# A change to a kernel

A Trainium2 kernel in raw Bass for eight cores. Each change is traced through the code before it is run; then its result is given, and at the end why.

## The inputs

From the reference program:

~~~python
kernel_name = 'mk_adaln_d1_jaxref_r8_4d2b70'
~~~

The reference program's inputs, by name, type and shape, before any split over the cores:

~~~text
L0_attn_x: float32 [8, 512, 128]
L0_attn_Wqkv: float32 [384, 128]
L0_attn_Wg: float32 [16, 128]
L0_attn_bg: float32 [16]
L0_attn_Wb: float32 [16, 128]
L0_attn_bb: float32 [16]
L0_attn_Wout: float32 [128, 128]
L0_ffn_norm1_w: float32 [128]
L0_ffn_norm2_w: float32 [128]
L0_ffn_wq: float32 [128, 128]
L0_ffn_wk: float32 [128, 128]
L0_ffn_wv: float32 [128, 128]
L0_ffn_wo: float32 [128, 128]
L0_ffn_router_w: float32 [128, 8]
L0_ffn_sh_gate: float32 [128, 256]
L0_ffn_sh_up: float32 [128, 256]
L0_ffn_sh_down: float32 [256, 128]
L0_ffn_e_gate: float32 [8, 128, 256]
L0_ffn_e_up: float32 [8, 128, 256]
L0_ffn_e_down: float32 [8, 256, 128]
L0_c: float32 [8, 128]
L0_wmod: float32 [128, 768]
~~~

## The kernel

This version passes the check below. Parts that the changes do not touch are left out, as marked.

~~~python
from contextlib import ExitStack
import concourse.bass as bass
from concourse import mybir
F32 = mybir.dt.float32
BF16 = mybir.dt.bfloat16
F32R = mybir.dt.float32r
ALU = mybir.AluOpType
ACT = mybir.ActivationFunctionType
AX = mybir.AxisListType.X
AXY = mybir.AxisListType.XY
P = 128
def adaln_block(nc, x, c, wmod, w_in, w_out, biases, w_attn, w_rout, norms, w_experts, out):
    T, D = x.shape
    H = (w_in.shape[1] - 3 * D) // 2
    DH = D // H
    NT = T // P
    E = w_rout.shape[1]
    FF = w_experts.shape[2] // 3
    NF = FF // P
    NE = E + 1
    LN_EPS, RMS_EPS, L2_EPS = 1e-5, 1e-6, 1e-12
    SCALE = float(DH) ** -0.5
    assert D == P and NT * P == T
    NSEG = P // H
    L = T // NSEG
    C = DH
    N = L // C
    R = 2 * DH
    HALF = N // 2
    PAIRED = 3
    PAIRED0 = 2
    WARM_START = 10
    WARM_H = 4
    WARM_TRANSFERS = 7
    WARM_SCORES = 1
    WARM_NORM = 4
    RHS_AT = 2
    NO = 4
    QPART = (0, 0, 0, 1, 1, 2)
    KPART = (0, 1, 2, 0, 1, 0)
    ROWS = DH * len(QPART)
    MROWS = 3
    NP = H // 2
    HT, TPH = T // 2, NT // 2
    NU = 2 * TPH
    PLACED = 2
    GP = 3
    GC = DH + 1
    NM = NE * NF
    LAG = 10
    NA = 8
    NGU = 4
    FIRST_WEIGHED = (3, 5)
    WPARTS = 2
    rows_dram = nc.dram_tensor("score_rows", [2, NP - PLACED, 2, DH, len(QPART), T], BF16, kind="Internal").ap()
    comb_dram = nc.dram_tensor("combine_rows", [2, TPH * E, P], F32, kind="Internal").ap()
    top = ExitStack()
    with top:
        def sem(name):
            return top.enter_context(nc.semaphore(name))
        def sb(name, shape, dt=F32, stack=top):
            return stack.enter_context(nc.sbuf_tensor(name, shape, dt))
        psum = top.enter_context(nc.psum_tensor("psum", [P, 8, 512], F32))
        def bank(i):
            return psum[:, i, :]
# ... lines 66 to 83 left out
        ones_rows = sb("ones_rows", [P, 1])
        v_ext = sb("v_ext", [P, NT, H, 32])
# ... lines 86 to 160 left out
        with ExitStack() as gdn:
            def gb(name, shape, dt=F32):
                return sb(name, shape, dt, gdn)
            c_col = gb("c_col", [P, 1])
# ... lines 165 to 172 left out
            PPS = sum(N * (C - j) * R for j in range(C))
# ... lines 174 to 201 left out
            TB = C * HALF * R * DH
# ... lines 203 to 207 left out
            SS, SD = (NSEG - 1) * DH * DH, (NSEG - 1) * D
# ... lines 209 to 211 left out
            sbd = tb1[:, 2 * SS + SD:2 * SS + 2 * SD].rearrange("p (s c) -> p s c", c=D)
            assert L * R + 2 * NSEG * D + T <= TB and 2 * SS + 2 * SD <= TB
            py = gb("py", [P, N, C, R])
            tr = gb("tr", [P, N, DH, DH])
            sprod = gb("sprod", [P, N, R, DH, DH + 1])
            sh = gb("sh", [P, N + 1, R, DH])
            rep = gb("rep", [P, NSEG, H, DH])
            head_mask = gb("head_mask", [P, H])
            row_mask = gb("row_mask", [P, DH])
            cprod = gb("cprod", [P, NSEG - 1, DH, DH + 1])
            start = gb("start", [P, NSEG, DH])
        ffn = top.enter_context(ExitStack())
        def fb(name, shape, dt=F32):
            return sb(name, shape, dt, ffn)
        qs = fb("qs", [P, NP, T], BF16)
        ks = fb("ks", [P, 2, NP, T], BF16)
        w_hi = fb("w_hi", [P, NE, 3 * FF], F32R)
        w_lo = fb("w_lo", [P, NE, 3 * FF], F32R)
        w_raw = fb("w_raw", [P, 2, 3 * FF])
        t512 = fb("t512", [P, NT, D])
        xf = fb("xf", [P, NT, D])
        xr = fb("xr", [P, NT, D])
        sums = fb("sums", [P, NT])
        rstd_f = fb("rstd_f", [P, NT])
        hTf = fb("hTf", [P, T])
        parts = fb("parts", [P, 2, 3, T], BF16)
        rest = fb("rest", [P, 2, T])
        negm = fb("negm", [P, 2, TPH, 2])
        mrest = fb("mrest", [P, 2, 2, TPH, 2])
        NX = 4
        mrows = fb("mrows", [P, 2, HT], BF16)
        ex = fb("ex", [P, NX, 2, 2 * HT])
        cb_first = fb("cb_first", [P, E, TPH, P])
        after = ex[:, :, :, :].rearrange("p b k t -> p (b k t)")
        SL = max(NGU * HT, 2 * 2 * HT)
        sl = after[:, 0:NGU * HT].rearrange("p (b t) -> p b t", t=HT)
        cb = (cb_first, after[:, SL:SL + E * HT].rearrange("p (e t n) -> p e t n", e=E, n=P))
        hid = ks[:, :, :, :].rearrange("p g j t -> p (g j t)").bitcast(F32).rearrange("p (b t) -> p b t", t=HT)
        NH = hid.shape[1]
        ct = fb("ct", [P, 2, HT])
        rc = fb("rc", [P, TPH, 2 * GP])
        ctx = fb("ctx", [P, NT, D])
        ctxT = fb("ctxT", [P, T])
        x3 = fb("x3", [P, NT, D])
        h2T = fb("h2T", [P, T])
        rt = fb("rt", [P, 5, TPH, E])
        r1 = fb("r1", [P, 8, TPH])
        comb = fb("comb", [P, TPH, E])
        combT = fb("combT", [TPH * E, P])
        h2_hi = fb("h2_hi", [P, T], F32R)
        h2_lo = fb("h2_lo", [P, T], F32R)
        act_hi = fb("act_hi", [P, NA, HT], F32R)
        act_lo = fb("act_lo", [P, NA, HT], F32R)
        dT = fb("dT", [P, T])
        s_ao = sem("attention1_out")
# ... lines 267 to 283 left out
        s_p3 = [sem(f"{name}_third_part") for name in "qk"]
        s_k0 = sem("first_keys_out_dve")
        s_v = sem("v_out")
        s_ring = sem("ring_units")
        s_rows_set = sem("score_rows_initialised")
        s_stored = [sem(f"{name}_parts_stored") for name in "qk"]
        s_spread = [sem(f"{name}_rows_loaded") for name in "qk"]
        s_rel_act = sem("ring_released_act")
        s_rel_dve = sem("ring_released_dve")
        s_beside = sem("maxima_beside_q")
# ... lines 294 to 327 left out
        NWA, NWF = 3, 3
        turns = [(h, p) for h in range(2) for p in range(NP)]
        NW = len(turns)
# ... lines 331 to 337 left out
        TAIL = (("context_rows", 1, 3), ("output_projection", 6, 4), ("residual", 6, 4), ("rms", 7, 6),
# ... lines 339 to 343 left out
        LAST_SLOT = max(at for _, at, _ in TAIL)
        FIRST_TAIL = (NP + 2) * NU + 4
        def tail_at(h, slot):
            return [(kind, h, 0) for kind, *at in TAIL if at[h] == slot]
# ... lines 348 to 371 left out
        def expert_steps():
# ... lines 373 to 378 left out
            for u in range(2 * NM + LAG):
# ... lines 380 to 398 left out
                if u - LAG == NM + 9:
                    steps.append(("block_out", 0, 0))
            return steps + [("down_out", 1, 0), ("block_out", 1, 0)]
        order = [("place_q", 0, 0), ("place_k", 0, 0)]
        for w in range(NW + 2):
            order += attention_window(w)
        left = [step for e in range(NE) for step in [("weights_high", e, 0)] + [("weights_low", e, i) for i in range(WPARTS)] if step not in order]
        order += left
        order += expert_steps()
        readers = {"place_q": (s_rel_act, "place_q"), "place_k": (s_rel_act, "place_k"), "maxima": (s_rel_act, "maxima"),
                   "scores": (s_rel_dve, "scores"), "context": (s_rel_dve, "context"),
                   "context_rows": (s_rel_act, "context_rows"), "output_projection": (s_rel_dve, "residual"),
                   "h2_rows": (s_rel_act, "h2_rows"), "logits": (s_rel_dve, "best_logit"),
                   "combine_rows": (s_rel_dve, "combine_out"), "block_out": (s_rel_dve, "block_out")}
        second_down = ("down", NM, 0)
        ring = [u for u in order if u[0] in readers or u == second_down]
        place_of = {u: i for i, u in enumerate(ring)}
        def released(u):
            reader, kind = readers[u[0]]
            until = order.index((kind, u[1], u[2])) + 1
            kinds = [k for r, k in readers.values() if r is reader]
            return reader, sum(1 + (s[0] == "place_k" and s[1] > 0) for s in order[:until] if s[0] in kinds)
        def ring_bank(u):
            return bank(place_of[u] % 3)
        def tiles(h):
            return range(h * TPH, (h + 1) * TPH)
        def half_of(h):
            return slice(h * HT, (h + 1) * HT)
        block = top.enter_context(nc.Block())
        @block.sync
        def _(sp):
            sp.dma_start(x_tok[:, :, :], x.rearrange("(t p) d -> p t d", p=P)).then_inc(s_x, 16)
            sp.dma_start(w_in_sb[:, :], w_in).then_inc(s_w, 16)
            sp.dma_start(bias_sb[:, :], biases).then_inc(s_w, 16)
            sp.dma_start(w_out_sb[:, :], w_out).then_inc(s_w, 16)
            sp.dma_start(w_attn_sb[:, :, :], w_attn).then_inc(s_wf, 16)
            sp.dma_start(w_rout_sb[:, :], w_rout).then_inc(s_wf, 16)
            sp.dma_start(norm_w[:, :], norms).then_inc(s_wf, 16)
            sp.wait_ge(s_oT, 1)
            for e in range(2):
                sp.dma_start(w_raw[:, e, :], w_experts[:, e, :]).then_inc(s_we[e], 16)
            def store(i, first, n, part, broadcast, ready, value):
                sp.wait_ge(ready, value)
                src = parts[PLACED * 2 * DH:P, i, part:part + 1, :] if broadcast else parts[PLACED * 2 * DH:P, i, part:part + n, :]
                if broadcast and n > 1:
                    src = src.broadcast_to([P - PLACED * 2 * DH, n, T])
                dst = rows_dram[i].rearrange("p g d r t -> (p g d) r t")
                sp.dma_start(dst[:, first:first + n, :], src).then_inc(s_stored[i], 16)
            store(0, 0, 3, 0, True, s_p1, 1)
            store(1, 5, 1, 0, True, s_p1, 2)
            store(0, 3, 2, 1, True, s_p2, 1)
            store(1, 3, 2, 0, False, s_p2, 2)
            store(0, 5, 1, 2, True, s_p3[0], 1)
            store(1, 0, 3, 0, False, s_p3[1], 1)
            sp.wait_ge(s_rows_set, 1)
            for i in range(2):
                sp.wait_ge(s_stored[i], 16 * 3)
                for g in range(2):
                    dst = (ks[:, g] if i else qs)[64 * g:64 * g + ROWS, PLACED:NP, :]
                    sp.dma_start(dst, rows_dram[i, :, g].rearrange("p d r t -> (d r) p t")).then_inc(s_spread[i], 16)
            for e in range(2, NE):
                sp.wait_ge(s_wlo, WPARTS * (e - 1))
                sp.dma_start(w_raw[:, e % 2, :], w_experts[:, e, :]).then_inc(s_we[e % 2], 16)
            for h in range(2):
                sp.wait_ge(s_cmT, h + 1)
                sp.dma_start(comb_dram[h], combT[:, :]).then_inc(s_cst, 16)
                sp.wait_ge(s_cst, 16 * (h + 1))
                if h:
                    sp.wait_ge(s_pv, 2 * NW)
                spread = comb_dram[h].rearrange("(t e) n -> e t n", e=E)
                per = E // 4
                for e in range(E):
                    sp.dma_start(cb[h][:, e], spread[e].partition_broadcast(P)).then_inc(s_cld[h][e // per], 16)
            for tt in range(NT):
                sp.wait_ge(s_fin, tt + 1)
                sp.dma_start(out[tt * P:(tt + 1) * P, :], x_tok[:, tt, :]).then_inc(s_st, 16)
            sp.wait_ge(s_st, 16 * NT)
            sp.wait_ge(s_cst, 32)
        @block.gpsimd
        def _(pool):
            done = [0]
            def link(ins):
                done[0] += 1
                ins.then_inc(s_pch, 1)
                pool.wait_ge(s_pch, done[0])
# ... lines 484 to 494 left out
            def root(s_from, value, src, small, dst, s_to):
                n = dst.shape[1]
                pool.wait_ge(s_from, value)
                link(pool.tensor_tensor(above[:, 0:n], src, eps_wide[:, small, 0:n], ALU.add))
                pool.tensor_tensor(dst, above[:, 0:n], minus_half[:, 0:n], ALU.pow).then_inc(s_to, 1)
            root(s_var, NT, mv[:, :, 1], 0, rstd[:, :], s_rstd)
# ... lines 501 to 534 left out
            link(pool.memset(place[:, :, :, :, :], 0.0))
            heads = ident[:, 0:PLACED * 2 * DH].rearrange("p (j g d) -> p j g d", g=2, d=DH)
            for i, plan in enumerate((QPART, KPART)):
                for r, part in enumerate(plan):
                    dst = place[:, i, part].rearrange("p j (g c) -> p j g c", g=2)[:, :, :, r:ROWS:len(QPART)]
                    pool.tensor_copy(dst, heads).then_inc(s_place, 1)
            pool.wait_ge(s_wz, 1)
# ... lines 542 to 544 left out
            for i in range(PAIRED):
                pool.wait_ge(s_tb, C + 2 * i + 2)
                pool.tensor_tensor(tb[:, 1, 2 * i], tb[:, 1, 2 * i], tb[:, 1, 2 * i + 1], ALU.add).then_inc(s_tb_pairs, 1)
            link(pool.memset(v_ext[:, :, :, :], 0.0))
            for j in range(GP):
                pool.memset(v_ext[:, :, :, :].rearrange("p t (j g) c -> p t j g c", g=2)[:, :, j:NP:GP, :, GC * j + DH], 1.0).then_inc(s_place, 1)
            pool.memset(mpad[:, :, :, :], 0.0).then_inc(s_place, 1)
            pool.wait_ge(s_place, 1 + GP + 2 * len(QPART))
            for n in range(1, N - 1):
                pool.wait_ge(s_py, 1 + n // HALF)
                pool.wait_ge(s_state, n)
                if n > NO:
                    pool.wait_ge(s_ops_step, n - NO)
                pool.tensor_tensor(oprod[:, n % NO], py[:, n, :, DH:R].unsqueeze(2).broadcast_to([P, C, R, DH]),
                                   sh[:, n].unsqueeze(1).broadcast_to([P, C, R, DH]), ALU.mult).then_inc(s_op, 1)
            pool.wait_ge(s_pps, 2)
            link(pool.memset(qs[:, PLACED:NP, :], 0.0))
            for g in range(2):
                own, other = slice(64 * g, 64 * (g + 1)), slice(64 * (1 - g), 64 * (2 - g))
                link(pool.memset(ks[own, g, PLACED:NP, :], 1.0))
                link(pool.memset(ks[other, g, :, :], 0.0))
            pool.sem_inc(s_rows_set, 1)
            root(s_var2, NT, mv[:, :, 1], 0, rstd[:, :], s_rstd2)
            root(s_rms, NT, sums[:, :], 1, rstd_f[:, :], s_rmss)
            def split_maxima(w):
                pool.wait_ge(*released(("scores", w, NU - 1)))
                if w >= 2:
                    pool.wait_ge(s_ring, place_of[("maxima", w - 2, 0)] + 1)
                hi, mid, lo = (mpad[:, w % 2].rearrange("p t (g c) -> p t g c", g=2)[:, :, :, ROWS + i] for i in range(MROWS))
                m, a, b = negm[:, w % 2], mrest[:, w % 2, 0], mrest[:, w % 2, 1]
                link(pool.tensor_copy(hi, m))
                link(pool.tensor_tensor(a, m, hi, ALU.subtract))
                link(pool.tensor_copy(mid, a))
                pool.tensor_tensor(lo, a, mid, ALU.subtract).then_inc(s_mpart, 1)
            def maxima_beside(w):
                h, p = turns[w]
                pool.wait_ge(*released(("maxima", w, 0)))
                if p >= PLACED:
                    pool.wait_ge(s_spread[0], 32)
                pool.tensor_tensor(qs[:, p, half_of(h)], mrows[:, w % 2, :], qs[:, p, half_of(h)], ALU.add).then_inc(s_beside, 1)
            def weights_low(e, i):
                pool.wait_ge(s_whi, e + 1)
                piece = slice(i * 3 * FF // WPARTS, (i + 1) * 3 * FF // WPARTS)
                pool.tensor_tensor(w_lo[:, e, piece], w_raw[:, e % 2, piece], w_hi[:, e, piece], ALU.subtract).then_inc(s_wlo, 1)
            def hidden_low(u):
                pool.wait_ge(s_ahi, u + 1)
                pool.tensor_tensor(act_lo[:, u % NA, :], hid[:, u % NH, :], act_hi[:, u % NA, :], ALU.subtract).then_inc(s_alo, 1)
            for kind, a, b in order:
                if kind == "split":
                    split_maxima(a)
# ... lines 595 to 598 left out
                elif kind == "rms_root":
                    mine = slice(a * TPH, (a + 1) * TPH)
                    root(s_rms2, (a + 1) * TPH, sums[:, mine], 1, rstd_f[:, mine], s_rms2s)
                elif kind == "difference_exp" and a == 1:
                    pool.wait_ge(s_dd, 2)
                    pool.tensor_tensor(r1[:, 5, :], e_base[:, 0:TPH], r1[:, 4, :], ALU.pow).then_inc(s_de, 1)
                elif kind == "block_residual":
                    mine = slice(a * TPH, (a + 1) * TPH)
                    pool.wait_ge(s_x3, (a + 1) * TPH)
                    link(pool.tensor_tensor(t512[:, mine, :], x3[:, mine, :], rows[:, 3, :].unsqueeze(1).broadcast_to([P, TPH, D]), ALU.mult))
                    pool.tensor_tensor(x_tok[:, mine, :], x_tok[:, mine, :], t512[:, mine, :], ALU.add).then_inc(s_y0, 1)
                elif kind == "hidden":
                    hidden_low(a)
        @block.scalar
        def _(act):
# ... lines 614 to 621 left out
            act.wait_ge(s_xnT, 1)
            act.activation(hT[:, :], bank(2), ACT.Identity, scale=scale_shift[:, 1:2], bias=scale_shift[:, 0:1]).then_inc(s_hT, 1)
            for g in (0, 2):
                act.wait_ge(s_proj, g + 1)
# ... lines 626 to 635 left out
            for i in range(2):
                act.activation(gl[:, i, :], bank(2)[:, i * L:(i + 1) * L], ACT.Sigmoid, bias=bias_sb[:, i:i + 1]).then_inc(s_gates_out, 1)
            act.wait_ge(s_ss, 1)
            act.activation(ss[:, :, :], ss[:, :, :], ACT.Sqrt).then_inc(s_norm, 1)
# ... lines 640 to 642 left out
            for f in range(2):
# ... lines 644 to 648 left out
                lo = 1 - f
                act.activation(tr[:, at + lo:at + HALF], src[:, lo:, DH:R, :], ACT.Copy).then_inc(s_tbo, 1)
                act.activation(sprod[:, at + lo:at + HALF, 0:DH, :, DH], src[:, lo:, 0:DH, :], ACT.Copy).then_inc(s_tbo, 1)
                act.wait_ge(s_pps, f + 1)
                act.activation(py[:, at:at + HALF].rearrange("p n i r -> p (n i r)"), bank(2 + f), ACT.Copy).then_inc(s_py, 1)
            act.wait_ge(s_ops_step, HALF - 1)
            act.activation(o16[:, 0:L // 2, :].rearrange("p t r -> p (t r)"), bank(4), ACT.Copy).then_inc(s_o16, 1)
# ... lines 656 to 660 left out
            def by_token_out(turn, g):
                act.wait_ge(s_t1, turn + 1)
                dst = tok16[:, g // 2, :, :, 4 * (g % 2):4 * (g % 2) + 4].rearrange("t s h r -> t r (s h)")
                act.activation(dst, psum[0:L, g, :].rearrange("t (r c) -> t r c", r=4), ACT.Copy).then_inc(s_tok, 1)
# ... lines 665 to 682 left out
            act.wait_ge(s_xrT, 2)
            act.activation(hTf[:, 0:T // 2], bank(6)[:, 0:T // 2], ACT.Copy, scale=norm_w[:, 0:1]).then_inc(s_hTf, 1)
            for i in range(2):
                act.wait_ge(s_qk, i + 1)
                act.activation(parts[:, i, 0, :], bank(3 + i), ACT.Copy).then_inc(s_p1, 1)
            for i in range(2):
                act.wait_ge(s_rest, i + 1)
                act.activation(parts[:, i, 1, :], rest[:, i, :], ACT.Copy).then_inc(s_p2, 1)
            def placed_q(p):
                u = ("place_q", p, 0)
                act.wait_ge(s_ring, place_of[u] + 1)
                act.activation(qs[:, p, :], ring_bank(u), ACT.Copy).then_inc(s_rel_act, 1)
            def placed_k(p):
                u = ("place_k", p, 0)
                act.wait_ge(s_ring, place_of[u] + 1)
                for g in range(1 if p == 0 else 2):
                    own = slice(64 * g, 64 * (g + 1))
                    act.activation(ks[own, g, p, :], ring_bank(u)[own], ACT.Identity, bias=ones_rows[own, 0:1]).then_inc(s_rel_act, 1)
            def maxima_out(w):
                u = ("maxima", w, 0)
                act.wait_ge(s_ring, place_of[u] + 1)
                if w >= 2:
                    act.wait_ge(s_beside, w - 1)
                act.activation(mrows[:, w % 2, :], ring_bank(u)[:, 0:HT], ACT.Copy).then_inc(s_rel_act, 1)
            def exponentials(n):
                act.wait_ge(s_x2, n + 1)
                if n >= NX:
                    act.wait_ge(s_pv, n - NX + 1)
                act.activation(ex[:, n % NX], psum[:, 3 + 2 * (n % 2):5 + 2 * (n % 2), :], ACT.Exp, scale=SCALE).then_inc(s_ex, 1)
            def weighted(g):
                if g == len(groups) - 1:
                    act.activation(pause[:, :], eps_wide[:, 0, 0:1], ACT.Silu)
                act.wait_ge(s_pv, 2 * groups[g][-1] + 2)
                if g >= 2:
                    act.wait_ge(s_ring, place_of[("context", g - 2, 0)] + 1)
                act.activation(ct[:, g % 2, :], bank(7)[:, 0:HT], ACT.Copy).then_inc(s_ct, 1)
            def weights_high(e):
                act.wait_ge(s_we[e % 2], 16 * (e // 2 + 1))
                act.activation(w_hi[:, e, :], w_raw[:, e % 2, :], ACT.Copy).then_inc(s_whi, 1)
            def context_rows_out(h):
                u = ("context_rows", h, 0)
                act.wait_ge(s_ring, place_of[u] + 1)
                act.activation(ctxT[:, half_of(h)], ring_bank(u)[:, 0:HT], ACT.Copy).then_inc(s_rel_act, 1)
            def squares(h):
                for tt in tiles(h):
                    act.wait_ge(s_x3, tt + 1)
                    act.activation(t512[:, tt, :], x3[:, tt, :], ACT.Square, accum_out=sums[:, tt:tt + 1]).then_inc(s_rms2, 1)
            def h2_rows_out(h):
                u = ("h2_rows", h, 0)
                act.wait_ge(s_ring, place_of[u] + 1)
                act.activation(h2T[:, half_of(h)], ring_bank(u)[:, 0:HT], ACT.Copy, scale=norm_w[:, 1:2]).then_inc(s_rel_act, 1)
                act.wait_ge(*released(u))
                act.activation(h2_hi[:, half_of(h)], h2T[:, half_of(h)], ACT.Copy).then_inc(s_h2hi, 1)
            def silu(u):
                act.wait_ge(s_gu, u + 1)
                act.activation(sl[:, u % NGU, :], bank(3 + u % NGU)[:, 0:HT], ACT.Silu).then_inc(s_sl, 1)
            def hidden_high(u):
                if u % NM < NF:
                    act.wait_ge(s_prod, u + 1)
                else:
                    act.wait_ge(s_wtd, u + 1 - (u // NM + 1) * NF)
                if u >= NA:
                    act.wait_ge(s_dn, u - NA + 1)
                act.activation(act_hi[:, u % NA, :], hid[:, u % NH, :], ACT.Copy).then_inc(s_ahi, 1)
            for kind, a, b in order:
                if kind == "place_q":
# ... lines 749 to 775 left out
                elif kind == "down_out":
                    act.wait_ge(s_dn, (a + 1) * NM)
                    src = ring_bank(second_down) if a else bank(7)
                    act.activation(dT[:, half_of(a)], src[:, 0:HT], ACT.Copy, scale=gb_col[:, 0:1]).then_inc(s_dT, 1)
        @block.vector
        def _(dve):
            count = [0]
            def link(ins):
                count[0] += 1
                ins.then_inc(s_vch, 1)
                dve.wait_ge(s_vch, count[0])
# ... lines 787 to 799 left out
            link(dve.tensor_copy(gb_col[:, :], bank(1)[:, 2:3]))
            dve.tensor_scalar(scale_shift[:, 1:2], bank(1)[:, 1:2], 1.0, None, ALU.add).then_inc(s_cols, 1)
            dve.wait_ge(s_rstd, 1)
            dve.wait_ge(s_var, NT)
# ... lines 804 to 826 left out
            for i in range(2):
                dve.wait_ge(s_sq, i + 1)
                dve.tensor_reduce(ss[:, i, :], sq[:, i].rearrange("p d t -> p t d"), AX, ALU.add).then_inc(s_ssum, 1)
            dve.wait_ge(s_ssum, 2)
            link(dve.tensor_scalar(ss[:, :, :], ss[:, :, :], L2_EPS * L2_EPS, None, ALU.max))
# ... lines 832 to 835 left out
            def decay(k):
                link(dve.tensor_tensor(flat[:, :, k * C:C * C:C + 1], flat[:, :, (k - 1) * C:(C - 1) * C:C + 1], a[:, :, k:C], ALU.mult))
# ... lines 838 to 868 left out
            for f in range(2):
# ... lines 870 to 873 left out
                if f == 0:
                    for i in range(C - 2 * PAIRED0, C, 2):
                        dve.wait_ge(s_tb, i + 2)
                        dve.tensor_tensor(tb[:, 0, i], tb[:, 0, i], tb[:, 0, i + 1], ALU.add).then_inc(s_tb_pairs0, 1)
            dve.wait_ge(s_tbo, 1)
            dve.wait_ge(s_mask, 1)
            dve.sem_inc(s_state, 1)
            for n in range(1, N):
                if n in (1, HALF):
                    dve.wait_ge(s_tbo, 3 if n == 1 else 5)
                link(dve.tensor_tensor(sprod[:, n, :, :, 0:DH], sh[:, n].unsqueeze(2).broadcast_to([P, R, DH, DH]),
                                       tr[:, n].rearrange("p j k -> p k j").unsqueeze(1).broadcast_to([P, R, DH, DH]), ALU.mult))
# ... lines 886 to 912 left out
            def row_of(j):
                return rows[:, j, :].unsqueeze(1).broadcast_to([P, NT, D])
            for tt in range(NT):
                dve.wait_ge(s_ao, tt // 2 * 2 + 2)
# ... lines 917 to 926 left out
            for tt in range(NT):
                dve.scalar_tensor_tensor(xf[:, tt, :], t512[:, tt, :], rstd[:, tt:tt + 1], rows[:, 1, :], ALU.mult, ALU.add).then_inc(s_xf, 1)
            dve.wait_ge(s_xf, NT)
            dve.wait_ge(s_rmss, 1)
            for tt in range(NT):
                dve.tensor_scalar(xr[:, tt, :], xf[:, tt, :], rstd_f[:, tt:tt + 1], None, ALU.mult).then_inc(s_xr, 1)
            dve.wait_ge(s_xrT, NT)
            dve.wait_ge(s_normw, 1)
            dve.tensor_scalar(hTf[:, T // 2:T], bank(7)[:, 0:T // 2], norm_w[:, 0:1], None, ALU.mult).then_inc(s_hTf_dve, 1)
            for i in range(2):
                dve.wait_ge(s_p1, i + 1)
                dve.tensor_tensor(rest[:, i, :], bank(3 + i), parts[:, i, 0, :], ALU.subtract).then_inc(s_rest, 1)
            for i in range(2):
                dve.wait_ge(s_p2, i + 1)
                dve.wait_ge(s_rest, i + 1)
                dve.tensor_tensor(parts[:, i, 2, :], rest[:, i, :], parts[:, i, 1, :], ALU.subtract).then_inc(s_p3[i], 1)
            def values_out(j):
                for tt in range(NT):
                    pairs = v_ext[:, tt].rearrange("p (j g) c -> p j g c", g=2)[:, j:NP:GP, :, GC * j:GC * j + DH]
                    dve.tensor_copy(pairs, bank(5).rearrange("p (t j g d) -> p t j g d", t=NT, g=2, d=DH)[:, tt, j:NP:GP]).then_inc(s_v, 1)
            dve.wait_ge(s_vp, 1)
            for j in range(GP - 1):
                values_out(j)
            u = ("place_k", 0, 0)
            dve.wait_ge(s_ring, place_of[u] + 1)
            second = slice(64, P)
            dve.tensor_scalar(ks[second, 1, 0, :], ring_bank(u)[second], ones_rows[second, 0:1], None, ALU.add).then_inc(s_k0, 1)
            values_out(GP - 1)
            def row_maximum(w, i):
                u = ("scores", w, i)
                dve.wait_ge(s_ring, place_of[u] + 1)
                if i == 0 and w >= 2:
                    dve.wait_ge(s_mpart, w - 1)
                dve.tensor_reduce(negm[:, w % 2, i // 2, i % 2:i % 2 + 1], ring_bank(u), AX, ALU.max, negate=True).then_inc(s_rel_dve, 1)
            def context(g):
                u = ("context", g, 0)
                h, first = turns[groups[g][0]]
                n = 2 * len(groups[g])
                dve.wait_ge(s_ring, place_of[u] + 1)
                got = ring_bank(u)[:, 0:TPH * 2 * GP * GC].rearrange("p (t h c) -> p t h c", t=TPH, c=GC)[:, :, 0:n]
                link(dve.reciprocal(rc[:, :, 0:n], got[:, :, :, DH]))
                mine = ctx[:, h * TPH:(h + 1) * TPH, 2 * first * DH:(2 * first + n) * DH]
                link(dve.tensor_tensor(mine.rearrange("p t (h d) -> p t h d", d=DH),
                                       got[:, :, :, 0:DH], rc[:, :, 0:n].unsqueeze(3).broadcast_to([P, TPH, n, DH]), ALU.mult))
                dve.sem_inc(s_rel_dve, 1)
                dve.sem_inc(s_ctx, 1)
            def residual(h):
                u = ("output_projection", h, 0)
                dve.wait_ge(s_ring, place_of[u] + 1)
                for tt in tiles(h):
                    at = tt % TPH * D
                    dve.tensor_tensor(x3[:, tt, :], xf[:, tt, :], ring_bank(u)[:, at:at + D], ALU.add).then_inc(s_x3, 1)
                dve.wait_ge(s_x3, (h + 1) * TPH)
                dve.sem_inc(s_rel_dve, 1)
            def rms_scale(h):
                dve.wait_ge(s_rms2s, h + 1)
                for tt in tiles(h):
                    dve.tensor_scalar(xr[:, tt, :], x3[:, tt, :], rstd_f[:, tt:tt + 1], None, ALU.mult).then_inc(s_xr2, 1)
            def h2_rest(h):
                dve.wait_ge(s_h2hi, h + 1)
                dve.tensor_tensor(h2_lo[:, half_of(h)], h2T[:, half_of(h)], h2_hi[:, half_of(h)], ALU.subtract).then_inc(s_h2lo, 1)
            def wide(i):
                return r1[:, i, :].unsqueeze(2).broadcast_to([P, TPH, E])
            def best_logit(h):
                u = ("logits", h, 0)
                dve.wait_ge(s_ring, place_of[u] + 1)
                lg = ring_bank(u)[:, 0:TPH * E].rearrange("p (t e) -> p t e", t=TPH)
                link(dve.tensor_reduce(r1[:, 1, :], lg, AX, ALU.max))
                link(dve.tensor_tensor(rt[:, 0], lg, wide(1), ALU.subtract))
                dve.sem_inc(s_rel_dve, 1)
                dve.sem_inc(s_lgm, 1)
            def first_of(pick):
                link(dve.tensor_reduce(r1[:, 1, :], pick, AX, ALU.max))
                link(dve.tensor_tensor(pick, pick, wide(1), ALU.is_equal))
            def find_first():
                link(dve.scalar_tensor_tensor(rt[:, 2], rt[:, 0], 0.0, rank[:, :, :], ALU.is_ge, ALU.mult))
                first_of(rt[:, 2])
            def find_second():
                link(dve.scalar_tensor_tensor(rt[:, 3], rt[:, 2], -3e38, rt[:, 0], ALU.mult, ALU.add))
                link(dve.tensor_reduce(r1[:, 3, :], rt[:, 3], AX, ALU.max))
                link(dve.tensor_tensor(rt[:, 4], rt[:, 3], wide(3), ALU.is_equal))
                link(dve.tensor_tensor(rt[:, 4], rt[:, 4], rank[:, :, :], ALU.mult))
                first_of(rt[:, 4])
            def difference(h):
                dve.wait_ge(s_lge, h + 1)
                link(dve.tensor_reduce(r1[:, 2, :], rt[:, 1], AX, ALU.add))
                link(dve.reciprocal(r1[:, 2, :], r1[:, 2, :]))
                link(dve.tensor_tensor(rt[:, 1], rt[:, 1], rt[:, 4], ALU.mult))
                link(dve.tensor_reduce(r1[:, 4, :], rt[:, 1], AX, ALU.add))
                link(dve.scalar_tensor_tensor(r1[:, 4, :], r1[:, 4, :], 1.0, r1[:, 2, :], ALU.subtract, ALU.mult))
                dve.sem_inc(s_dd, 1)
            def shares(h):
                dve.wait_ge(s_de, h + 1)
                link(dve.tensor_scalar(r1[:, 6, :], r1[:, 5, :], 1.0, None, ALU.add))
                link(dve.reciprocal(r1[:, 6, :], r1[:, 6, :]))
                link(dve.tensor_tensor(r1[:, 7, :], r1[:, 5, :], r1[:, 6, :], ALU.mult))
            def combine():
                link(dve.tensor_tensor(rt[:, 2], rt[:, 2], wide(6), ALU.mult))
                link(dve.tensor_tensor(rt[:, 4], rt[:, 4], wide(7), ALU.mult))
                link(dve.tensor_tensor(comb[:, :, :], rt[:, 2], rt[:, 4], ALU.add))
                dve.sem_inc(s_cm, 1)
            def combine_out(h):
                u = ("combine_rows", h, 0)
                dve.wait_ge(s_ring, place_of[u] + 1)
                if h:
                    dve.wait_ge(s_cst, 16)
                link(dve.tensor_copy(combT[:, :], ring_bank(u)[0:TPH * E, 0:P]))
                dve.sem_inc(s_rel_dve, 1)
                dve.sem_inc(s_cmT, 1)
            def product(u):
                dve.wait_ge(s_sl, u + 1)
                if u >= NH:
                    dve.wait_ge(s_alo, u - NH + 1)
                dve.tensor_tensor(hid[:, u % NH, :], bank(3 + u % NGU)[:, HT:2 * HT], sl[:, u % NGU, :], ALU.mult).then_inc(s_prod, 1)
            def weigh(u):
                h, e = u // NM, u % NM // NF - 1
                if u % NF == 0 and e % (E // 4) == 0:
                    dve.wait_ge(s_cld[h][e // (E // 4)], 16 * (E // 4))
                dve.wait_ge(s_prod, u + 1)
                dve.tensor_tensor(hid[:, u % NH, :], hid[:, u % NH, :], cb[h][:, e].rearrange("p t n -> p (t n)"), ALU.mult).then_inc(s_wtd, 1)
            def block_out(h):
                u = ("block_out", h, 0)
                dve.wait_ge(s_y0, h + 1)
                dve.wait_ge(s_ring, place_of[u] + 1)
                for tt in tiles(h):
                    at = tt % TPH * P
                    dve.tensor_tensor(x_tok[:, tt, :], x_tok[:, tt, :], ring_bank(u)[:, at:at + P], ALU.add).then_inc(s_fin, 1)
            for kind, a, b in order:
                if kind == "scores":
# ... lines 1056 to 1085 left out
        def _(pe):
            def keep_warm(n, dst, rhs):
                for _ in range(n):
                    pe.matmul(dst, ident[:, :], rhs, start=True, stop=True)
# ... lines 1090 to 1112 left out
            def lanes_of(b, comp):
                for d in range(DH):
                    src = qkv[:, comp].rearrange("p s (h d) -> p d (s h)", d=DH)[:, d, :]
                    last = pe.transpose(bank(b)[:, d * L:(d + 1) * L], src, ident[0:L, 0:L])
                last.then_inc(s_lanes, 1)
# ... lines 1118 to 1148 left out
            def output_factors(f):
                half = slice(f * HALF, (f + 1) * HALF)
                dst = bank(2 + f).rearrange("p (n i r) -> p n i r", n=HALF, r=R)
                for j in range(C):
                    pe.wait_ge(s_pp, j + 1)
                    pe.matmul(dst[:, :, j:C, :], ident[:, :], pp[j][:, half], start=(j == 0), stop=False, skip_group_check=True)
                pe.wait_ge(s_qg, 1)
                pe.matmul(dst[:, :, :, DH:R], ident[:, :], qg[:, half], start=False, stop=True, skip_group_check=True).then_inc(s_pps, 1)
            transfers(0)
            output_factors(0)
# ... lines 1159 to 1219 left out
            def by_token(b, lhsT, rhs, n=D):
                for tt in range(NT):
                    last = pe.matmul(bank(b)[:, tt * n:(tt + 1) * n], lhsT[:, tt * P:(tt + 1) * P], rhs, start=(tt == 0), stop=True, skip_group_check=True)
                return last
            pe.wait_ge(s_oT, 1)
            for tt in range(NT):
                dst = bank(4 + tt // 2)[:, tt % 2 * D:(tt % 2 + 1) * D]
                pe.matmul(dst, oT[:, tt * P:(tt + 1) * P], w_out_sb[:, :], start=False, stop=True, skip_group_check=True).then_inc(s_ao, 1)
            pe.wait_ge(s_var2, NT)
            keep_warm(WARM_NORM, bank(2), oT[:, :])
# ... lines 1230 to 1238 left out
            def take(u):
                i = place_of[u]
                if i >= 3:
                    pe.wait_ge(*released(ring[i - 3]))
                return ring_bank(u)
            def placement(kind, p):
                i = 0 if kind == "place_q" else 1
                dst = take((kind, p, 0))
                pe.wait_ge(s_p3[i], 1)
                pe.wait_ge(s_place, 1 + GP + 2 * len(QPART))
                for part in range(3):
                    last = pe.matmul(dst, place[:, i, part, p, :], parts[:, i, part, :], start=(part == 0), stop=(part == 2))
                last.then_inc(s_ring, 1)
            def scores(w, i):
                h, p = turns[w]
                dst = take(("scores", w, i))
                if w == 0 and i == 0:
                    pe.wait_ge(s_rows_set, 1)
                    pe.wait_ge(s_k0, 1)
                if i == 0 and p < PLACED:
                    pe.wait_ge(*released(("place_k", p, 0)))
                elif i == 0:
                    for loaded in s_spread:
                        pe.wait_ge(loaded, 32)
                if w == 0 and i == TPH * 2 - 1:
                    keep_warm(WARM_SCORES, bank(7)[:, 0:HT], oT[:, 0:HT])
                tt, g = h * TPH + i // 2, i % 2
                pe.matmul(dst, qs[:, p, tt * P:(tt + 1) * P], ks[:, g, p, :], start=True, stop=True).then_inc(s_ring, 1)
            def maxima(w):
                dst = take(("maxima", w, 0))
                pe.wait_ge(s_mpart, w + 1)
                for tt in range(TPH):
                    last = pe.matmul(dst[:, tt * P:(tt + 1) * P], mpad[:, w % 2, tt, :], ident_bf[:, :], start=(tt == 0), stop=True, skip_group_check=True)
                last.then_inc(s_ring, 1)
            def shifted(w, j):
                h, p = turns[w]
                n = 2 * w + j
                if j == 0:
                    pe.wait_ge(s_beside, w + 1)
                if n >= 2:
                    pe.wait_ge(s_ex, n - 1)
                elif n == 0:
                    pe.wait_ge(s_v, GP * NT)
                    pe.wait_ge(s_rest, 2)
                for i in range(2):
                    kt = 2 * j + i
                    for g in range(2):
                        last = pe.matmul(bank(3 + 2 * (n % 2) + i)[:, half_of(g)], ks[:, g, p, kt * P:(kt + 1) * P], qs[:, p, half_of(h)], start=True, stop=True, skip_group_check=True)
                last.then_inc(s_x2, 1)
            def values(w, j):
                p = turns[w][1]
                n, g_turns = 2 * w + j, groups[group_of[w]]
                first, final = n == 2 * g_turns[0], n == 2 * g_turns[-1] + 1
                pe.wait_ge(s_ex, n + 1)
                if first and group_of[w]:
                    pe.wait_ge(s_ct, group_of[w])
                for i in range(2):
                    for g in range(2):
                        at = 32 * (2 * i + g)
                        last = pe.matmul(bank(7)[at:at + 32, 0:HT], v_ext[:, 2 * j + i, 2 * p + g, :], ex[:, n % NX, i, half_of(g)],
                                         start=first, stop=final, tile_position=(0, at))
                last.then_inc(s_pv, 1)
            def contexts(g):
                dst = take(("context", g, 0))
                pe.wait_ge(s_ct, g + 1)
                n = 2 * GP * GC
                for tt in range(TPH):
                    last = pe.matmul(dst[:, tt * n:(tt + 1) * n], ct[:, g % 2, tt * P:(tt + 1) * P], gather[:, :, :, :].rearrange("p j g c -> p (j g c)"),
                                     start=(tt == 0), stop=True, skip_group_check=True)
                last.then_inc(s_ring, 1)
            def transposed(u, src, h):
                dst = take(u)
                for i, tt in enumerate(tiles(h)):
                    last = pe.transpose(dst[:, i * P:(i + 1) * P], src[:, tt, :], ident[:, :])
                last.then_inc(s_ring, 1)
            def projected(u, lhsT, rhs, h, n):
                dst = take(u)
                for i, tt in enumerate(tiles(h)):
                    last = pe.matmul(dst[:, i * n:(i + 1) * n], lhsT[:, tt * P:(tt + 1) * P], rhs, start=(i == 0), stop=True, skip_group_check=True)
                last.then_inc(s_ring, 1)
            def exactly(dst, w, rhs_hi, rhs_lo, start, stop):
                e, columns = w
                pe.matmul(dst, w_hi[:, e, columns], rhs_hi, start=start, stop=False, skip_group_check=True)
                pe.matmul(dst, w_lo[:, e, columns], rhs_hi, start=False, stop=False, skip_group_check=True)
                return pe.matmul(dst, w_hi[:, e, columns], rhs_lo, start=False, stop=stop, skip_group_check=True)
            def weights(u, which):
                at = which * FF + u % NF * P
                return u % NM // NF, slice(at, at + P)
            def gate_up(u):
                h = u // NM
                if u % NM == 0:
                    pe.wait_ge(s_h2lo, h + 1)
                if u < NM and u % NF == 0:
                    pe.wait_ge(s_wlo, WPARTS * (u // NF + 1))
                if u >= NGU:
                    pe.wait_ge(s_prod, u - NGU + 1)
                else:
                    pe.wait_ge(s_ex, 2 * NW - 1 + u // 2)
                dst = bank(3 + u % NGU)
                exactly(dst[:, 0:HT], weights(u, 0), h2_hi[:, half_of(h)], h2_lo[:, half_of(h)], True, True)
                exactly(dst[:, HT:2 * HT], weights(u, 1), h2_hi[:, half_of(h)], h2_lo[:, half_of(h)], True, True).then_inc(s_gu, 1)
            def down(u):
                if u == 0:
                    pe.wait_ge(s_ct, len(groups))
                dst = take(second_down) if u == NM else ring_bank(second_down) if u > NM else bank(7)
                pe.wait_ge(s_alo, u + 1)
                exactly(dst[:, 0:HT], weights(u, 2), act_hi[:, u % NA, :], act_lo[:, u % NA, :], u % NM == 0, u % NM == NM - 1).then_inc(s_dn, 1)
                if u == NM:
                    pe.sem_inc(s_ring, 1)
            for kind, a, b in order:
# ... lines 1349 to 1373 left out
                elif kind == "combine_rows":
                    pe.wait_ge(s_cm, a + 1)
                    pe.transpose(take(u)[0:TPH * E, 0:P], comb[:, :, :].rearrange("p t e -> p (t e)"), ident[:, :]).then_inc(s_ring, 1)
                elif kind == "gate_up":
                    gate_up(a)
                elif kind == "down":
                    down(a)
                elif kind == "block_out":
                    pe.wait_ge(s_dT, a + 1)
                    dst = take(u)
                    for i, tt in enumerate(tiles(a)):
                        last = pe.transpose(dst[:, i * P:(i + 1) * P], dT[:, tt * P:(tt + 1) * P], ident[:, :])
                    last.then_inc(s_ring, 1)
NCORES = 8
def build(nc, shapes):
    args = [nc.dram_tensor(name, shape, F32, kind="ExternalInput").ap() for name, shape in shapes]
    out = nc.dram_tensor("out", shapes[0][1], F32, kind="ExternalOutput").ap()
    adaln_block(nc, *args, out)
def kernel(L0_attn_x, L0_attn_Wqkv, L0_attn_Wg, L0_attn_bg, L0_attn_Wb, L0_attn_bb, L0_attn_Wout,
# ... lines 1393 to 1397 left out
    def arr(a):
        return np.ascontiguousarray(a)
    x = arr(L0_attn_x)
    D = x.shape[2]
    H = L0_attn_Wg.shape[0]
    w_in = arr(np.concatenate([arr(L0_attn_Wqkv), arr(L0_attn_Wg), arr(L0_attn_Wb)], axis=0).T)
    biases = arr(np.tile(np.stack([arr(L0_attn_bg), arr(L0_attn_bb)], axis=1), (P // H, 1)))
# ... lines 1405 to 1421 left out
~~~

## The check

Each version is built for the chip and then run in the instruction-level simulator with its race detector on. The run must end, and the outputs must be finite and agree with the reference within bounds. A version can fail by a data race, a semaphore race, a deadlock, NaN or inf, wrong values, a read of memory that it has not written, or a refusal by the build. The simulator fills memory that was never written with NaN and refuses most reads of bytes that still belong to an earlier tile.

## Change 1, to the kernel above

~~~diff
--- before.py
+++ after.py
@@ -224,7 +224,7 @@
         def fb(name, shape, dt=F32):
             return sb(name, shape, dt, ffn)
         qs = fb("qs", [P, NP, T], BF16)
-        ks = fb("ks", [P, 2, NP, T], BF16)
+        ks = fb("ks", [P, NP, T], BF16)
         w_hi = fb("w_hi", [P, NE, 3 * FF], F32R)
         w_lo = fb("w_lo", [P, NE, 3 * FF], F32R)
         w_raw = fb("w_raw", [P, 2, 3 * FF])
@@ -246,8 +246,8 @@
         SL = max(NGU * HT, 2 * 2 * HT)
         sl = after[:, 0:NGU * HT].rearrange("p (b t) -> p b t", t=HT)
         cb = (cb_first, after[:, SL:SL + E * HT].rearrange("p (e t n) -> p e t n", e=E, n=P))
-        hid = ks[:, :, :, :].rearrange("p g j t -> p (g j t)").bitcast(F32).rearrange("p (b t) -> p b t", t=HT)
-        NH = hid.shape[1]
+        NH = 16
+        hid = fb("hid", [P, NH, HT])
         ct = fb("ct", [P, 2, HT])
         rc = fb("rc", [P, TPH, 2 * GP])
         ctx = fb("ctx", [P, NT, D])
@@ -417,13 +417,15 @@
             reader, kind = readers[u[0]]
             until = order.index((kind, u[1], u[2])) + 1
             kinds = [k for r, k in readers.values() if r is reader]
-            return reader, sum(1 + (s[0] == "place_k" and s[1] > 0) for s in order[:until] if s[0] in kinds)
+            return reader, sum(s[0] in kinds for s in order[:until])
         def ring_bank(u):
             return bank(place_of[u] % 3)
         def tiles(h):
             return range(h * TPH, (h + 1) * TPH)
         def half_of(h):
             return slice(h * HT, (h + 1) * HT)
+        def head(g):
+            return slice(64 * g, 64 * (g + 1))
         block = top.enter_context(nc.Block())
         @block.sync
         def _(sp):
@@ -454,7 +456,7 @@
             for i in range(2):
                 sp.wait_ge(s_stored[i], 16 * 3)
                 for g in range(2):
-                    dst = (ks[:, g] if i else qs)[64 * g:64 * g + ROWS, PLACED:NP, :]
+                    dst = (ks if i else qs)[64 * g:64 * g + ROWS, PLACED:NP, :]
                     sp.dma_start(dst, rows_dram[i, :, g].rearrange("p d r t -> (d r) p t")).then_inc(s_spread[i], 16)
             for e in range(2, NE):
                 sp.wait_ge(s_wlo, WPARTS * (e - 1))
@@ -559,10 +561,7 @@
                                    sh[:, n].unsqueeze(1).broadcast_to([P, C, R, DH]), ALU.mult).then_inc(s_op, 1)
             pool.wait_ge(s_pps, 2)
             link(pool.memset(qs[:, PLACED:NP, :], 0.0))
-            for g in range(2):
-                own, other = slice(64 * g, 64 * (g + 1)), slice(64 * (1 - g), 64 * (2 - g))
-                link(pool.memset(ks[own, g, PLACED:NP, :], 1.0))
-                link(pool.memset(ks[other, g, :, :], 0.0))
+            link(pool.memset(ks[:, PLACED:NP, :], 1.0))
             pool.sem_inc(s_rows_set, 1)
             root(s_var2, NT, mv[:, :, 1], 0, rstd[:, :], s_rstd2)
             root(s_rms, NT, sums[:, :], 1, rstd_f[:, :], s_rmss)
@@ -695,9 +694,8 @@
             def placed_k(p):
                 u = ("place_k", p, 0)
                 act.wait_ge(s_ring, place_of[u] + 1)
-                for g in range(1 if p == 0 else 2):
-                    own = slice(64 * g, 64 * (g + 1))
-                    act.activation(ks[own, g, p, :], ring_bank(u)[own], ACT.Identity, bias=ones_rows[own, 0:1]).then_inc(s_rel_act, 1)
+                own = head(0) if p == 0 else slice(0, P)
+                act.activation(ks[own, p, :], ring_bank(u)[own], ACT.Identity, bias=ones_rows[own, 0:1]).then_inc(s_rel_act, 1)
             def maxima_out(w):
                 u = ("maxima", w, 0)
                 act.wait_ge(s_ring, place_of[u] + 1)
@@ -949,8 +947,7 @@
                 values_out(j)
             u = ("place_k", 0, 0)
             dve.wait_ge(s_ring, place_of[u] + 1)
-            second = slice(64, P)
-            dve.tensor_scalar(ks[second, 1, 0, :], ring_bank(u)[second], ones_rows[second, 0:1], None, ALU.add).then_inc(s_k0, 1)
+            dve.tensor_scalar(ks[head(1), 0, :], ring_bank(u)[head(1)], ones_rows[head(1), 0:1], None, ALU.add).then_inc(s_k0, 1)
             values_out(GP - 1)
             def row_maximum(w, i):
                 u = ("scores", w, i)
@@ -1263,7 +1260,7 @@
                 if w == 0 and i == TPH * 2 - 1:
                     keep_warm(WARM_SCORES, bank(7)[:, 0:HT], oT[:, 0:HT])
                 tt, g = h * TPH + i // 2, i % 2
-                pe.matmul(dst, qs[:, p, tt * P:(tt + 1) * P], ks[:, g, p, :], start=True, stop=True).then_inc(s_ring, 1)
+                pe.matmul(dst, qs[head(g), p, tt * P:(tt + 1) * P], ks[head(g), p, :], start=True, stop=True, tile_position=(64 * g, 0)).then_inc(s_ring, 1)
             def maxima(w):
                 dst = take(("maxima", w, 0))
                 pe.wait_ge(s_mpart, w + 1)
@@ -1283,7 +1280,8 @@
                 for i in range(2):
                     kt = 2 * j + i
                     for g in range(2):
-                        last = pe.matmul(bank(3 + 2 * (n % 2) + i)[:, half_of(g)], ks[:, g, p, kt * P:(kt + 1) * P], qs[:, p, half_of(h)], start=True, stop=True, skip_group_check=True)
+                        last = pe.matmul(bank(3 + 2 * (n % 2) + g)[:, half_of(i)], ks[head(g), p, kt * P:(kt + 1) * P], qs[head(g), p, half_of(h)],
+                                         start=True, stop=True, tile_position=(64 * g, 0), skip_group_check=True)
                 last.then_inc(s_x2, 1)
             def values(w, j):
                 p = turns[w][1]
@@ -1295,7 +1293,7 @@
                 for i in range(2):
                     for g in range(2):
                         at = 32 * (2 * i + g)
-                        last = pe.matmul(bank(7)[at:at + 32, 0:HT], v_ext[:, 2 * j + i, 2 * p + g, :], ex[:, n % NX, i, half_of(g)],
+                        last = pe.matmul(bank(7)[at:at + 32, 0:HT], v_ext[:, 2 * j + i, 2 * p + g, :], ex[:, n % NX, g, half_of(i)],
                                          start=first, stop=final, tile_position=(0, at))
                 last.then_inc(s_pv, 1)
             def contexts(g):
~~~

### Trace

1. Hunks in order.
- `ks` goes from `[P, 2, NP, T]` to `[P, NP, T]` BF16.
- `hid` stops being a bitcast view of `ks` and becomes its own `[P, NH, HT]` FP32 tensor, with `NH = 16`.
- `released` counts each `place_k` once.
- `head(g)` is added: partitions 64g to 64g+64.
- The spread DMA writes `ks` at partitions 64g to 64g+ROWS.
- Pool's four `ks` memsets become one, of 1.0.
- `placed_k` does one activation per unit (head 0 only for p = 0).
- The DVE copy of the second key half writes `ks[head(1), 0]`.
- `scores` and `shifted` contract 64 partitions at `tile_position=(64 * g, 0)`. `shifted` swaps bank and half between i and g, and `values` swaps its `ex` index.

2. Sizes. `rest[:, i, :]` takes a whole bank, so T = 512, NT = 4, HT = 256, TPH = 2, NU = 4. With P = 128, `bank(b)[:, d * L:(d + 1) * L]` with DH·L ≤ 512 and PLACED·2·DH columns fits H = 16: DH = 8, ROWS = 48, NP = 8. The old `hid` had 2·8·512·2 bytes = 16384, that is 4096 floats, or 16 blocks of 256. `NH = 16` equals the old value, so `product`'s wait `s_alo >= u - NH + 1` guards the same reuse.

3. Space. `ks` gives back 8 KiB and `hid` takes 16, a net growth of 8 KiB per partition. With E = 8 and FF = 256 the printed ffn tensors come to about 168 KiB. About 208 KiB is usable, and the outer tensors are partly left out. Of these, `v_ext` (8 KiB), `x_tok` (2 KiB) and `w_in_sb` (under 2) are small. The total cannot be formed exactly, but nothing printed puts it near the limit.

4. Does the new layout collide with the gdn buffers, whose addresses the ffn stack reuses? `qs` keeps its place and `ks` starts at the same offset, 8 KiB later. The early writer is Pool, after `pool.wait_ge(s_pps, 2)`. It now writes `ks[:, 2:8]`, offsets 10 to 16 KiB. The old g = 0 memsets covered those bytes on all 128 partitions, so the early footprint is a subset of the old one. The tensors that moved are written later: `w_raw` after `sp.wait_ge(s_oT, 1)`, `w_hi` after `s_we`, `t512` and `xf` behind `s_ao`. The gdn declarations are partly left out, so the exact new overlap is not shown. No printed writer of a shifted tensor runs before the attention output.

5. Is every row of `ks` that is read also written? For p ≥ 2 Pool writes 1.0 on all 128 partitions, then `sem_inc(s_rows_set)`. SP waits for that, then DMAs rows 0–47 and 64–111. Rows 48–63 and 112–127 stay 1.0. `qs` in those rows is zero until `mrows` adds the three maximum parts at 64g+48 to 64g+50, so these rows behave as before. For p = 1 ACT writes all 128 partitions. For p = 0 ACT writes 0–63 and DVE writes 64–127; `scores(0, 0)` waits for `s_k0` and for `released(("place_k", 0, 0))`. The zero rows that masked the other head are gone, but the contraction now names only `head(g)` in both operands, so they are not needed.

6. Do ACT and DVE race on `ks[:, 0]`? They now share byte offsets but not partitions. In PSUM they read quadrants 0–1 and 2–3 of one bank, which the Trainium skill's PSUM page allows at the same time. Disjoint partitions settle both memories.

7. Semaphore counts. Previously `place_k` for p = 0 gave one increment of `s_rel_act` and p = 1 gave two. Now `placed_k` issues one activation each time, and `sum(s[0] in kinds for s in order[:until])` counts one. With place_q 0, place_k 0, the values are 1 and 2; a later place_q 1, place_k 1 would add one apiece. `maxima`, `context_rows` and `h2_rows` already added one. Thresholds and increments agree, so `take` neither passes early nor hangs on this count.

8. Row tiles. Two TensorE writes from different row tiles of one tiling mode may not reach one bank and quadrant together. In `scores`, w = 0: i = 0 (g = 0), i = 1 (g = 1) and i = 2 (g = 0) are separate ring units, and neighbours in the ring get different banks through `place_of[u] % 3`. A bank comes back three units later, and `take` then waits for the reader of the old unit, which itself waited for that unit's matmul. A g = 1 matmul therefore cannot overlap a g = 0 matmul in one bank.

9. `shifted`, n = 0: i=0 g=0 to bank 3 columns 0–255; i=0 g=1 to bank 4 columns 0–255; i=1 g=0 to bank 3 columns 256–511; i=1 g=1 to bank 4 columns 256–511. For n = 1 the banks are 5 and 6; for n = 2, banks 3 and 4 again after `s_ex >= 1`. For the last, n = 31, they are 5 and 6. Each bank belongs to one row tile throughout. Under the old `+ i` indexing both tiles would have met in one bank; the swap prevents that. `start=True` on the second half clears only written bits, and no group accumulates here, so the first half's data remains.

10. One increment follows the last matmul, i=1 g=1. Could bank 3's last g = 0 write still be running when `s_x2` rises? The skill's TensorE page states that concurrent tiles' MATMULs complete in program order and that an increment on the last is sound. This closes.

11. Does the consumer agree? `exponentials` copies banks in order to `ex[:, n % NX]`, so the layout is now [g][i half]. `values` reads `ex[:, n % NX, g, half_of(i)]` with `v_ext[:, 2 * j + i, 2 * p + g, :]`: the key tile is 2j+i and the head is 2p+g, both matching. Output rows 32·(2i+g) are unchanged.

12. Operand legality. `lhsT` is [64, 128] and `rhs` [64, 512] or [64, 256], both BF16, starting at partition 0 or 64, equal to the row of the tile position. The output starts at partition 0, matching column 0, and stays within one bank. The 64-row position is allowed for these operands of 64 partitions.

13. `hid` first use: `product(0)` writes it, then `weigh` or `hidden_high` waits on `s_prod`. It no longer shares bytes with `ks`, which only removes a hazard. `sl` and the second `cb` still lie in `ex`; bank guards for `gate_up` (`s_ex` at 31 and 32) still cover banks 3–6. `attention_window` and `expert_steps` are partly left out and unchanged.

14. Weighing: no fault was found. The riskiest new accesses are the paired row tiles in `shifted`, closed by `bank(3 + 2 * (n % 2) + g)[:, half_of(i)]` together with the matching `ex` index. What remains is the unseen space total and gdn overlap, neither pointing to a failure. The forecast is a pass.

Verdict before the run: it passes the check (chance of passing: 84 in 100).

### Result

The version passed the check. It also gave the right result on a Trainium2 chip.

## Why change 1 passed

A near version failed with a data race:

~~~text
PsumBankConflict: PSUM bank conflict (core 0): Activation READ(psum) and the earlier DVE READ(psum) both use PSUM bank 1, partitions 0-31, and nothing orders them: the earlier instruction is DVE instruction #170 and engine Activation is only synchronized with DVE instructions through #161.
[cut]
~~~

From that version to this one:

~~~diff
--- before.py
+++ after.py
@@ -695,6 +695,6 @@
                 u = ("place_k", p, 0)
                 act.wait_ge(s_ring, place_of[u] + 1)
-                n = HT if p == 0 else T
-                act.activation(ks[:, p, 0:n], ring_bank(u)[:, 0:n], ACT.Identity, bias=ones_rows[:, 0:1]).then_inc(s_rel_act, 1)
+                own = head(0) if p == 0 else slice(0, P)
+                act.activation(ks[own, p, :], ring_bank(u)[own], ACT.Identity, bias=ones_rows[own, 0:1]).then_inc(s_rel_act, 1)
             def maxima_out(w):
                 u = ("maxima", w, 0)
@@ -948,5 +948,5 @@
             u = ("place_k", 0, 0)
             dve.wait_ge(s_ring, place_of[u] + 1)
-            dve.tensor_scalar(ks[:, 0, HT:T], ring_bank(u)[:, HT:T], ones_rows[:, 0:1], None, ALU.add).then_inc(s_k0, 1)
+            dve.tensor_scalar(ks[head(1), 0, :], ring_bank(u)[head(1)], ones_rows[head(1), 0:1], None, ALU.add).then_inc(s_k0, 1)
             values_out(GP - 1)
             def row_maximum(w, i):
~~~

The riskiest spot is the first key unit, whose PSUM bank two engines copy out: ACT in `placed_k` and DVE with the copy that raises `s_k0`. Both wait only for `s_ring` at `place_of[u] + 1`, so neither orders the other.

The ring starts with `("place_q", 0, 0)` and `("place_k", 0, 0)`, so `place_of[u] % 3` gives this unit bank 1. In this version ACT reads `ring_bank(u)[own]` with `own = head(0)`, partitions 0–63, and DVE reads `ring_bank(u)[head(1)]`, partitions 64–127. The quadrants are disjoint.

The near version split the same bank by columns, `[:, 0:n]` with `n = HT` and `[:, HT:T]`, on all partitions. Its message names an ACT read against DVE instruction #170 in bank 1, partitions 0–31. The message does not quote the lines, but these two copies are all that differs, and `placed_k` for p = 1 reads the whole bank in both versions. A conflict of either copy with another whole-bank read would have stayed, so these two copies are the pair.

The deciding rule is on the Trainium skill's PSUM page: two engines on one bank and quadrant collide, reads against reads included and at disjoint columns too, while different quadrants run clean. No chip run of the near version is shown. The kernel before the change was protected by the same split, `own` for g = 0 against `second = slice(64, P)`.

In `shifted`, `bank(3 + 2 * (n % 2) + g)` also keeps each row tile in its own bank.

The trace in hindsight. The forecast was right. Step 6 decided it: ACT and DVE read "quadrants 0–1 and 2–3 of one bank", exactly what the near version lacked. Step 9 closed the other risk, two row tiles in one bank. 

Recounted: the old `hid` is 2·8·512·2 = 16384 bytes, 16 blocks of 256 floats; growth is 16 − 8 = 8 KiB; n = 31 uses banks 5 and 6; `s_ex` is awaited at 31 and 32.

H = 16 in step 2, and E = 8 and FF = 256 in step 3, were assumed in the trace; the printed input shapes give them. The gdn overlap in step 4 and the space total rested on left-out lines. The pass settles that the build found space and the detector no race.

To carry over. When two engines share the copy-out of one PSUM bank with no wait between them, check that the split runs along 32-partition quadrants; disjoint columns do not prevent a collision, even between two reads.
